# RWKV-style time mixing followed by a six-layer windowed-attention transformer with gated feed-forward

A Trainium2 kernel in raw Bass, and a series of changes to it. Each change is traced through the code, then its result is given.

After the time-mixing phase, the transformer walks 24 items (6 layers by 4 batch entries), each of 4 blocks of 128 positions, as a first item, a `Fori` loop over items 1 to 23 and a closing tail. The sync engine streams each layer's `w_qkv` in 6 chunks through two slots of `w_raw`, and the pool splits each chunk into `w_hi` and `w_lo` and also builds the rotary `tables`. The tensor engine forms projections, scores, attention products and feed-forward products in eight PSUM banks, while the vector and scalar engines normalise, exponentiate and copy results out. A block passes through stages a, b and c, staggered by one step each. Inside the transformer, cross-engine order comes from counting semaphores, most of whose thresholds are computed from the item, block and chunk numbers.

## The inputs

The reference program's inputs, by name, type and shape:

~~~text
L0_attn_x: float32 [4, 512, 128]
L0_attn_W_rvk: float32 [384, 128]
L0_attn_W_out: float32 [128, 128]
L0_attn_time_decay: float32 [128]
L0_attn_time_first: float32 [128]
L0_ffn_Wqkv: float32 [6, 128, 3072]
L0_ffn_q_scale: float32 [6, 64]
L0_ffn_k_scale: float32 [6, 64]
L0_ffn_Wo: float32 [6, 1024, 128]
L0_ffn_ln_g: float32 [6, 128]
L0_ffn_ln_b: float32 [6, 128]
L0_ffn_W1: float32 [6, 128, 682]
L0_ffn_b1: float32 [6, 682]
L0_ffn_W2: float32 [6, 341, 128]
L0_ffn_b2: float32 [6, 128]
~~~

## The kernel

This version passes the check below. Parts that the changes do not touch are left out, as marked.

~~~python
from contextlib import ExitStack
import numpy as np
import concourse.bass as bass
from concourse import mybir
F32 = mybir.dt.float32
F32R = mybir.dt.float32r
BF16 = mybir.dt.bfloat16
I32 = mybir.dt.int32
ALU = mybir.AluOpType
ACT = mybir.ActivationFunctionType
AX = mybir.AxisListType
P = 128
BATCH, SEQ = 4, 512
DEPTH, HEADS, DH, WINDOW = 6, 16, 64, 32
INNER = HEADS * DH
NBLK = SEQ // P
NWIN = P // WINDOW
ITEMS = DEPTH * BATCH
BLOCKS = ITEMS * NBLK
CHUNK = 512
HPC = CHUNK // DH
QK_CHUNKS = 2 * INNER // CHUNK
V_CHUNKS = 2 * (INNER // CHUNK)
CHUNKS = QK_CHUNKS + V_CHUNKS
W_CHUNKS = 3 * INNER // CHUNK
PAIRS = HEADS // 2
DIM_INNER = int(P * 4 * 2 / 3)
HID = [P, P, DIM_INNER - 2 * P]
NHID = len(HID)
QK_SCALE = 8.0
EPS = 1e-5
NEG_BIG = -1e38
MASKED = -1e30
DVE_FIRST, DVE_BODY = 80, 100
def shape_constants():
# ... lines 36 to 60 left out
    return {"ident": ident, "center": center, "rot": rot,
            "mask": np.ascontiguousarray(mask.astype(np.float32))}
def need(eng, sem, value):
    if isinstance(value, int) and value <= 0:
        return
    eng.wait_ge(sem, value)
def rsqrt(eng, seq, x, y, tmp, tmp_i):
    seq(eng.tensor_scalar(tmp_i, x.bitcast(I32), 1, None, ALU.logical_shift_right))
    seq(eng.tensor_scalar(y.bitcast(I32), tmp_i, -1.0, float(0x5F3759DF), ALU.mult, ALU.add))
    for newton in range(3):
        seq(eng.tensor_tensor(tmp, x, y, ALU.mult))
        seq(eng.scalar_tensor_tensor(tmp, tmp, -0.5, y, ALU.mult, ALU.mult))
        last = eng.scalar_tensor_tensor(y, tmp, 1.5, y, ALU.add, ALU.mult)
        if newton < 2:
            seq(last)
    return last
class Chain:
    def __init__(self, eng, sem, base=0):
        self.eng, self.sem, self.count, self.base = eng, sem, 0, base
    def __call__(self, instruction):
        instruction.then_inc(self.sem, 1)
        self.count += 1
        self.eng.wait_ge(self.sem, self.base + self.count)
def build(nc, x, w_rvk, w_out, time_decay, time_first, w_qkv, q_scale, k_scale, w_o, ln_g, ln_b,
          w_1, b_1, w_2, b_2, ident_in, center_in, rot_in, mask_in, out):
    x_res_dram = nc.dram_tensor("x_res_scratch", (P, BATCH, SEQ), F32, kind="Internal").ap()
    with ExitStack() as whole:
        def sb(name, shape, dt=F32, ctx=whole):
            return ctx.enter_context(nc.sbuf_tensor(name, shape, dt))
        def sem(name, ctx=whole):
            return ctx.enter_context(nc.semaphore(name))
        bank = [whole.enter_context(nc.psum_tensor(f"bank{i}", [P, 512], F32)) for i in range(8)]
# ... lines 93 to 108 left out
def time_mixing(nc, sb_, sem_, bank, x, w_rvk, w_out, time_decay, time_first, q_scale, k_scale,
                ln_g, ln_b, b_1, b_2, ident_in, center_in, rot_in, mask_in, ident, center,
                mean_col, x_state, vecs, qk_rows, rot, mask_bf, ident_bf, x_res_dram):
    with ExitStack() as ctx:
        def sb(name, shape, dt=F32):
            return ctx.enter_context(nc.sbuf_tensor("mix_" + name, shape, dt))
        def sem(name):
            return ctx.enter_context(nc.semaphore(name))
# ... lines 117 to 164 left out
        def _(sp):
            sp.dma_start(ident[:], ident_in).then_inc(loaded_x, 16)
            sp.dma_start(x_nat[:], x.rearrange("b (j p) c -> p (b j) c", p=P)).then_inc(loaded_x, 16)
            sp.dma_start(w_rvk_nat[:], w_rvk.rearrange("(j p) c -> p j c", p=P)).then_inc(loaded_w, 16)
            sp.dma_start(w_out_nat[:], w_out).then_inc(loaded_w, 16)
            sp.dma_start(center[:], center_in).then_inc(loaded_w, 16)
            sp.dma_start(decay[:], time_decay.rearrange("(p a) -> p a", a=1)).then_inc(loaded_w, 16)
            sp.dma_start(first[:], time_first.rearrange("(p a) -> p a", a=1)).then_inc(loaded_w, 16)
            sp.dma_start(mask_f[:], mask_in).then_inc(loaded_t, 16)
            sp.dma_start(rot[:], rot_in).then_inc(loaded_t, 16)
            n_t = 2
            h = DH // 2
            for kind, src in ((0, q_scale), (2, k_scale)):
                rows = qk_rows[:, :, kind, :]
                swap = qk_rows[:, :, kind + 1, :]
                for dst, s in ((rows, src), (swap[:, :, 0:h], src[:, h:DH]), (swap[:, :, h:DH], src[:, 0:h])):
                    sp.dma_start(dst, s.rearrange("(o l) d -> o l d", o=1).to_broadcast(
                        [P, DEPTH, s.shape[1]])).then_inc(loaded_t, 16)
                    n_t += 1
            sp.wait_ge(rows_clear, 1)
            for c, src in ((2 * NHID, b_2), (2 * NHID + 1, ln_g), (2 * NHID + 2, ln_b)):
                sp.dma_start(vec_rows[DEPTH * c:DEPTH * (c + 1), :], src).then_inc(loaded_v, 16)
            for part in range(2):
                for j in range(NHID):
                    lo, c = part * DIM_INNER + j * P, part * NHID + j
                    sp.dma_start(vec_rows[DEPTH * c:DEPTH * (c + 1), 0:HID[j]],
                                 b_1[:, lo:lo + HID[j]]).then_inc(loaded_v, 16)
            for b in range(BATCH):
                sp.wait_ge(res_ready, b + 1)
                sp.dma_start(x_res_dram[:, b, :], x_res[:]).then_inc(stored, 16)
            sp.wait_ge(stored, 16 * BATCH)
            sp.wait_ge(loaded_t, 16 * n_t)
        @block.vector
        def _(dve):
# ... lines 199 to 208 left out
            for b in range(BATCH):
# ... lines 210 to 216 left out
                for j in range(NBLK):
                    dve.tensor_scalar(xn[:, j, :], x_nat[:, b * NBLK + j, :], mv[:, j, 0:1],
                                      rstd[:, j:j + 1], ALU.subtract, ALU.mult).then_inc(xn_ready, 1)
                dve.wait_ge(rvk_evac, 3 * b + 3)
                need(dve, e_ready, 2 * b)
# ... lines 222 to 252 left out
                need(dve, bc_ready, b)
                rsqrt(dve, seq, var[:], rstd2[:], nt[:], nti[:]).then_inc(rs_ready, 1)
                dve.wait_ge(bc_ready, b + 1)
                dve.wait_ge(cen_evac, 2 * b + 2)
# ... lines 257 to 262 left out
            dve.wait_ge(v_copied, 1)
            dve.wait_ge(xl_ready, BATCH)
        @block.scalar
        def _(act):
            act.wait_ge(loaded_w, 80)
            act.activation(exp_decay[:], decay[:], ACT.Exp).then_inc(exp_dec, 1)
            act.wait_ge(w_t_ready, 1)
            act.copy(w_rvk_t[:].rearrange("p j c -> p (j c)"), bank[0][:, 0:3 * P]).then_inc(w_t_evac, 1)
            act.copy(w_out_t[:], bank[0][:, 3 * P:4 * P]).then_inc(w_t_evac, 1)
            for b in range(BATCH):
                act.wait_ge(xt_ready, 2 * b + 1)
                act.copy(xn_t[:], bank[0][:]).then_inc(xt_evac, 1)
                act.wait_ge(xt_ready, 2 * b + 2)
                need(act, res_ready, b)
                act.copy(x_t[:], bank[1][:]).then_inc(xt_evac, 1)
                act.wait_ge(rvk_ready, 3 * b + 3)
                need(act, rwkv_ready, b)
                act.activation(er[:], bank[2][:], ACT.Exp, scale=-1.0).then_inc(rvk_evac, 1)
                act.copy(v_s[:], bank[3][:]).then_inc(rvk_evac, 1)
                act.copy(k_s[:], bank[4][:]).then_inc(rvk_evac, 1)
                act.wait_ge(d_ready, 2 * b + 1)
                act.activation(e1[:], d1[:], ACT.Exp).then_inc(e_ready, 1)
                act.wait_ge(d_ready, 2 * b + 2)
                act.activation(e2[:], d2[:], ACT.Exp).then_inc(e_ready, 1)
                act.wait_ge(g_ready, 2 * b + 1)
                act.activation(f1[:], g1[:], ACT.Exp).then_inc(f_ready, 1)
                act.wait_ge(g_ready, 2 * b + 2)
                act.activation(f2[:], g2[:], ACT.Exp).then_inc(f_ready, 1)
                act.wait_ge(cen_ready, b + 1)
                need(act, xl_ready, b)
                act.copy(xc[:], bank[6][:]).then_inc(cen_evac, 1)
                act.activation(xsq[:], bank[6][:], ACT.Square).then_inc(cen_evac, 1)
        @block.tensor
        def _(pe):
            pe.wait_ge(loaded_x, 32)
            pe.wait_ge(loaded_w, 80)
            for j in range(3):
                pe.transpose(bank[0][:, j * P:(j + 1) * P], w_rvk_nat[:, j, :], ident[:])
            pe.transpose(bank[0][:, 3 * P:4 * P], w_out_nat[:], ident[:]).then_inc(w_t_ready, 1)
            pe.wait_ge(w_t_evac, 2)
            for b in range(BATCH):
                pe.wait_ge(xn_ready, 4 * b + 4)
                for j in range(NBLK):
                    mm = pe.transpose(bank[0][:, j * P:(j + 1) * P], xn[:, j, :], ident[:])
                mm.then_inc(xt_ready, 1)
                for j in range(NBLK):
                    mm = pe.transpose(bank[1][:, j * P:(j + 1) * P], x_nat[:, b * NBLK + j, :], ident[:])
                mm.then_inc(xt_ready, 1)
                pe.wait_ge(xt_evac, 2 * b + 1)
                need(pe, xl_ready, b)
                for j in range(3):
                    pe.matmul(bank[2 + j][:], w_rvk_t[:, j, :], xn_t[:], start=True,
                              stop=True).then_inc(rvk_ready, 1)
                pe.wait_ge(rwkv_ready, b + 1)
                pe.matmul(bank[5][:], w_out_t[:], rwkv[:], start=True, stop=True).then_inc(o_ready, 1)
                pe.wait_ge(res_ready, b + 1)
                pe.matmul(bank[6][:], center[:], x_res[:], start=True, stop=True).then_inc(cen_ready, 1)
                pe.wait_ge(cen_evac, 2 * b + 2)
                for j in range(NBLK):
                    mm = pe.matmul(bank[7][:, j:j + 1], xsq[:, j * P:(j + 1) * P], mean_col[:],
                                   start=True, stop=True)
                mm.then_inc(st_ready, 1)
                pe.wait_ge(rs_ready, b + 1)
                for j in range(NBLK):
                    mm = pe.matmul(bank[2][:, j * P:(j + 1) * P],
                                   rstd2[:, j:j + 1].to_broadcast([P, P]), ident[:], start=True, stop=True)
                mm.then_inc(bc_ready, 1)
            pe.wait_ge(loaded_v, 16 * (3 + 2 * NHID))
            n_vec = DEPTH * (2 * NHID + 3)
            pe.transpose(bank[0][:, 0:n_vec], vec_rows[:], ident[0:n_vec, 0:n_vec]).then_inc(v_turned, 1)
def transformer(nc, bank, w_qkv, w_o, w_1, w_2, ident, center, mean_col, x_state, vecs, qk_rows,
                rot, mask_bf, ident_bf, vec_at):
    B1_UP, B1_GATE, B2, LN_G, LN_B = vec_at
    PAD = WINDOW
    NVEC = 2 * NHID + 3
    N_CONST = 6
    with ExitStack() as ctx:
        def sb(name, shape, dt=F32):
            return ctx.enter_context(nc.sbuf_tensor(name, shape, dt))
        def sem(name):
            return ctx.enter_context(nc.semaphore(name))
# ... lines 344 to 375 left out
        chunk_free, qk_evac, exp_ready = sem("chunk_free"), sem("qk_evac"), sem("exp_ready")
        p_evac, o_t_evac = sem("p_evac"), sem("o_t_evac")
        cen_evac, gelu_ready = sem("cen_evac"), sem("gelu_ready")
        xs_ready, rotated, summed, rnorm_ready = (sem(s) for s in ("xs_ready", "rotated", "summed", "rnorm_ready"))
        shifted_ready, o_normed, x1_done, xs2_ready = (sem(s) for s in ("scores_shifted", "o_normed", "x1_done", "xs2_ready"))
        rstd_ready, xn_ready, hidden_ready, x2_done = (sem(s) for s in ("rstd_ready", "xn_ready", "hidden_ready", "x2_done"))
        dve_seq, constants_ready = sem("dve_seq"), sem("constants_ready")
        qk_added, qk_normed, w_split, tables_ready = (sem(s) for s in ("qk_added", "qk_normed", "w_split", "tables_ready"))
        raw_used = sem("raw_used")
        def batch_slot(item):
            if isinstance(item, int):
                return x_state[:, item % BATCH, :]
            return x_state[:, bass.ds(item % BATCH, 1), :].rearrange("p b t -> p (b t)")
        def layer_of(item):
            return item // BATCH
        def steps(item, head, tail, back):
            for t in range(NBLK):
                if t - back >= 0:
                    yield (item, t - back, NBLK * item + t - back) if head else None
                else:
                    yield (item - 1, t - back + NBLK, NBLK * item + t - back) if tail else None
        def run(eng, body):
            body(0, True, False)
            with eng.Fori(1, ITEMS) as item:
                body(item, True, True)
            body(ITEMS, False, True)
        block = ctx.enter_context(nc.Block())
        @block.sync
        def _(sp):
            n_raw = 0
            for layer in range(DEPTH):
                for c in range(W_CHUNKS):
                    if n_raw >= 2:
                        sp.wait_ge(raw_used, n_raw - 1)
                    sp.dma_start(w_raw[:, c % 2, :],
                                 w_qkv[layer, :, c * CHUNK:(c + 1) * CHUNK]).then_inc(raw_loaded[c % 2], 16)
                    n_raw += 1
                    if c == W_CHUNKS - 1:
                        need(sp, x2_done, BATCH * layer)
                        sp.dma_start(w_o_s[:], w_o[layer].rearrange("(p r) n -> r p n", r=P)).then_inc(tail_w_loaded, 16)
                        sp.dma_start(w_1_s[:], w_1[layer]).then_inc(tail_w_loaded, 16)
                        sp.dma_start(w_2_s[:, 0:2, :], w_2[layer, 0:2 * P].rearrange("(j r) n -> r j n", r=P)).then_inc(tail_w_loaded, 16)
                        sp.dma_start(w_2_s[0:HID[2], 2, :], w_2[layer, 2 * P:]).then_inc(tail_w_loaded, 16)
        @block.gpsimd
        def _(pool):
            def raw_arrived(layer, c):
                pool.wait_ge(raw_loaded[c % 2], 16 * (W_CHUNKS // 2) * layer + 16 * (c // 2 + 1))
            def split_weights(layer):
                for c in range(W_CHUNKS):
                    cols = slice(c * CHUNK, (c + 1) * CHUNK)
                    pool.tensor_scalar(w_hi[:, cols], w_raw[:, c % 2, :], 1.0, 0.0, ALU.mult, ALU.add).then_inc(tables_ready, 1)
                    if c + 1 < W_CHUNKS:
                        raw_arrived(layer, c + 1)
                    pool.wait_ge(tables_ready, (W_CHUNKS + 4) * layer + 4 + c + 1)
                    pool.tensor_tensor(w_lo[:, cols], w_raw[:, c % 2, :], w_hi[:, cols].bitcast(F32),
                                       ALU.subtract).then_inc(raw_used, 1)
            def make_tables(layer):
                for kind in range(4):
                    if isinstance(layer, int):
                        dst, row = tables[:, layer % 2, kind, :, :], qk_rows[:, layer, kind, :]
                    else:
                        dst = tables[:, bass.ds(layer % 2, 1), kind, :, :].rearrange("p a t d -> p (a t) d")
                        row = qk_rows[:, bass.ds(layer % DEPTH, 1), kind, :].rearrange("p a d -> p (a d)")
                    pool.tensor_tensor(dst, rot[:, kind, :, :],
                                       row.unsqueeze(1).to_broadcast([P, NBLK, DH]), ALU.mult).then_inc(tables_ready, 1)
            raw_arrived(0, 0)
            make_tables(0)
            split_weights(0)
            pool.wait_ge(raw_used, W_CHUNKS)
            pool.engine_nop().then_inc(w_split, 1)
            def body(item, head, tail):
                for step, now in enumerate(steps(item, head, tail, 0)):
                    if now is None:
                        continue
                    _, t, g = now
                    par = t % 2
                    for c in range(QK_CHUNKS):
                        pool.wait_ge(rotated, QK_CHUNKS * g + c + 1)
                        pool.tensor_tensor(qk[:, par, c, :], qk[:, par, c, :], qk_sin[:, c, :],
                                           ALU.add).then_inc(qk_added, 1)
                    pool.wait_ge(rnorm_ready, g + 1)
                    for c in range(QK_CHUNKS):
                        pool.wait_ge(qk_added, QK_CHUNKS * g + c + 1)
                        view = qk[:, par, c, :].rearrange("p (h d) -> p h d", d=DH)
                        pool.tensor_tensor(view, view, rnorm[:, c * HPC:(c + 1) * HPC].unsqueeze(2)
                                           .to_broadcast([P, HPC, DH]), ALU.mult).then_inc(qk_normed, 1)
                if head:
                    def next_layer(layer):
                        pool.wait_ge(chunk_ready, CHUNKS * NBLK * (item + 1))
                        raw_arrived(layer, 0)
                        make_tables(layer)
                        split_weights(layer)
                        pool.wait_ge(raw_used, W_CHUNKS * (layer + 1))
                    if not isinstance(item, int):
                        with pool.If((item + 1) % BATCH + (item + 1 + 32 - ITEMS) // 32 == 0):
                            next_layer((item + 1) // BATCH)
                        pool.engine_nop().then_inc(w_split, 1)
                    else:
                        pool.engine_nop().then_inc(w_split, 1)
            run(pool, body)
        @block.vector
        def _(dve):
            seq = Chain(dve, dve_seq)
            def make_xs(item, base):
                xb = batch_slot(item)
                half = P // 2
                dve.tensor_copy(xs[0:half, :], xb[0:half, :]).then_inc(dve_seq, 1)
                dve.tensor_copy(xs[half:P, 1:SEQ], xb[half:P, 0:SEQ - 1]).then_inc(dve_seq, 1)
                dve.wait_ge(dve_seq, base + 2)
                dve.tensor_copy(xs_hi[:, PAD:], xs[:]).then_inc(dve_seq, 1)
                dve.wait_ge(dve_seq, base + 3)
                dve.tensor_tensor(xs_lo[:, PAD:], xs[:], xs_hi[:, PAD:].bitcast(F32),
                                  ALU.subtract).then_inc(xs_ready, 1)
            zeros = [xs[:, 0:1], xs_hi[:, 0:PAD].bitcast(F32), xs_lo[:, 0:PAD].bitcast(F32),
                     k_t[:, :, 0:PAD], xs2[:, 0:1]]
            for z in zeros:
                dve.memset(z, 0.0).then_inc(constants_ready, 1)
            dve.memset(v[:, :, :, :, DH:DH + 1], 1.0).then_inc(constants_ready, 1)
            assert len(zeros) + 1 == N_CONST
            dve.wait_ge(constants_ready, N_CONST)
            make_xs(0, 0)
            chained = {}
            def body(item, head, tail):
                seq.count = 0
                first = isinstance(item, int) and item == 0
                seq.base = 3 if first else DVE_FIRST + (item - 1) * DVE_BODY
                stage_a = list(steps(item, head, tail, 0))
                stage_b = list(steps(item, head, tail, 1))
                stage_c = list(steps(item, head, tail, 2))
                for step in range(NBLK):
                    if stage_a[step]:
                        _, t, g = stage_a[step]
                        par = t % 2
                        if t == 0:
                            need(dve, tables_ready, (W_CHUNKS + 4) * layer_of(item) + 4)
                        for c in range(QK_CHUNKS):
                            src = bank[c % 2][:].rearrange("p (h a d) -> p h a d", a=2, d=DH // 2)
                            kind = 2 * (c // 2)
                            def table(k):
                                if isinstance(item, int):
                                    return tables[:, layer_of(item) % 2, k, t, :]
                                return tables[:, bass.ds(layer_of(item) % 2, 1), k, t, :].rearrange("p a d -> p (a d)")
                            dve.wait_ge(chunk_ready, CHUNKS * g + c + 1)
                            need(dve, qk_turned, QK_CHUNKS * (g - 2) + c + 1)
                            dve.tensor_tensor(qk[:, par, c, :].rearrange("p (h d) -> p h d", d=DH),
                                              bank[c % 2][:].rearrange("p (h d) -> p h d", d=DH),
                                              table(kind).unsqueeze(1).to_broadcast([P, HPC, DH]),
                                              ALU.mult).then_inc(dve_seq, 1)
                            seq.count += 1
                            need(dve, qk_added, QK_CHUNKS * (g - 1) + c + 1)
                            dve.tensor_tensor(
# ... lines 527 to 530 left out
                        for c in range(QK_CHUNKS):
                            dve.wait_ge(chunk_free, CHUNKS * g + c + 1)
                            if c == 0:
                                need(dve, qk_normed, QK_CHUNKS * g)
                            dve.tensor_reduce(norm2[:, c * HPC:(c + 1) * HPC],
                                              squares[:, c % 2, :].rearrange("p (h d) -> p h d", d=DH),
                                              AX.X, ALU.add).then_inc(summed, 1)
                        dve.wait_ge(summed, QK_CHUNKS * (g + 1))
                        seq(dve.tensor_scalar(norm2[:], norm2[:], 1e-24, None, ALU.max))
                        rsqrt(dve, seq, norm2[:], rnorm[:], norm_t[:], norm_ti[:]).then_inc(rnorm_ready, 1)
                    if tail and step == 2:
                        m = item - 1
                        if isinstance(m, int):
                            seq(dve.tensor_copy(vec[:], vecs[:, :, layer_of(m)]))
                        else:
                            seq(dve.tensor_copy(vec[:], vecs[:, :, bass.ds(layer_of(m), 1)].rearrange("p c l -> p (c l)")))
                        dve.wait_ge(wo_ready, item)
                        dve.tensor_tensor(x1[:], bank[0][:], batch_slot(m), ALU.add).then_inc(x1_done, 1)
                        dve.wait_ge(x1_done, item)
                        half = P // 2
                        dve.tensor_copy(xs2[0:half, :], x1[0:half, :]).then_inc(xs2_ready, 1)
                        dve.tensor_copy(xs2[half:P, 1:SEQ], x1[half:P, 0:SEQ - 1]).then_inc(xs2_ready, 1)
                    if head and step == NBLK - 1:
                        dve.wait_ge(chunk_ready, CHUNKS * NBLK * (item + 1))
                        make_xs(item + 1, seq.base + seq.count)
                        seq.count += 3
                    if tail and step == NBLK - 1:
                        m = item - 1
                        dve.wait_ge(var_ready, item)
                        seq(dve.tensor_scalar(var[:], bank[0][:, 0:NBLK], EPS, None, ALU.add))
                        rsqrt(dve, seq, var[:], rstd[:], var_t[:], var_ti[:]).then_inc(rstd_ready, 1)
                        dve.wait_ge(rstd_wide, item)
                        dve.wait_ge(cen_evac, 2 * item)
                        seq(dve.scalar_tensor_tensor(xn[:], xc[:], vec[:, LN_G:LN_G + 1], bank[1][:],
                                                     ALU.mult, ALU.mult))
                        dve.tensor_scalar(xn[:], xn[:], vec[:, LN_B:LN_B + 1], None, ALU.add).then_inc(xn_ready, 1)
                    if stage_b[step]:
                        _, t, g = stage_b[step]
# ... lines 569 to 577 left out
                    if stage_c[step]:
                        _, t, g = stage_c[step]
                        for mm in range(2):
                            dve.wait_ge(o_ready, 2 * g + mm + 1)
                            for w in range(2):
                                o_bank = bank[6 + w][:, 0:4 * (DH + 1)].rearrange("p (s d) -> p s d", d=DH + 1)
                                dve.reciprocal(row_sum[:, mm, w, :].unsqueeze(2), o_bank[:, :, DH:DH + 1]).then_inc(dve_seq, 1)
                                seq.count += 1
                            dve.wait_ge(dve_seq, seq.base + seq.count)
                            need(dve, o_turned, 2 * (g - 1) + mm + 1)
                            for w in range(2):
                                o_bank = bank[6 + w][:, 0:4 * (DH + 1)].rearrange("p (s d) -> p s d", d=DH + 1)
                                dve.tensor_tensor(o[:, mm, w, :, :], o_bank[:, :, 0:DH],
                                                  row_sum[:, mm, w, :].unsqueeze(2).to_broadcast([P, 4, DH]),
                                                  ALU.mult).then_inc(o_normed, 1)
                    if tail and step == NBLK - 1:
                        m = item - 1
                        for j in range(NHID):
# ... lines 596 to 598 left out
                            dve.scalar_tensor_tensor(hidden[0:n, j, :], bank[0][0:n, :], vec[0:n, B1_UP + j:B1_UP + j + 1],
                                                     gated[0:n, :], ALU.add, ALU.mult).then_inc(hidden_ready, 1)
                        dve.wait_ge(y_ready, item)
                        dve.scalar_tensor_tensor(batch_slot(m), bank[0][:], vec[:, B2:B2 + 1], x1[:],
                                                 ALU.add, ALU.add).then_inc(x2_done, 1)
                        dve.wait_ge(x2_done, item)
                chained[(head, tail)] = seq.count
            body(0, True, False)
            assert chained[(True, False)] + 3 == DVE_FIRST, chained
            with dve.Fori(1, ITEMS) as item:
                body(item, True, True)
            assert chained[(True, True)] == DVE_BODY, chained
            body(ITEMS, False, True)
        @block.scalar
        def _(act):
            def body(item, head, tail):
                stage_a = list(steps(item, head, tail, 0))
                stage_b = list(steps(item, head, tail, 1))
                stage_c = list(steps(item, head, tail, 2))
                for step in range(NBLK):
                    if stage_a[step]:
                        _, t, g = stage_a[step]
                        for c in range(QK_CHUNKS):
                            act.wait_ge(rotated, QK_CHUNKS * g + c + 1)
                            need(act, summed, QK_CHUNKS * g + c - 1)
                            act.activation(squares[:, c % 2, :], bank[c % 2][:], ACT.Square).then_inc(chunk_free, 1)
                        for c in range(V_CHUNKS):
                            mm, hh = c // 2, c % 2
                            act.wait_ge(chunk_ready, CHUNKS * g + QK_CHUNKS + c + 1)
                            need(act, o_ready, 2 * (g - NBLK) + mm + 1)
                            act.copy(v[:, t, mm, hh * HPC:(hh + 1) * HPC, 0:DH],
                                     bank[c % 2][:].rearrange("p (h d) -> p h d", d=DH)).then_inc(chunk_free, 1)
                    if tail and step == 2:
                        act.wait_ge(cen_ready, item)
                        need(act, xn_ready, item - 1)
                        act.copy(xc[:], bank[1][:]).then_inc(cen_evac, 1)
                        act.activation(xsq[:], bank[1][:], ACT.Square).then_inc(cen_evac, 1)
                    if stage_b[step]:
                        _, t, g = stage_b[step]
                        for c in range(QK_CHUNKS):
                            act.wait_ge(qk_turned, QK_CHUNKS * g + c + 1)
                            need(act, scores_ready, 2 * g)
                            src = bank[2 + c % 2][:].rearrange("p (h d) -> p h d", d=P)
                            pairs = slice(4 * (c % 2), 4 * (c % 2) + 4)
                            dst = q_t[:, pairs, :] if c < 2 else k_t[:, pairs, PAD + P * t:PAD + P * (t + 1)]
                            act.copy(dst, src).then_inc(qk_evac, 1)
                        for r in range(2):
                            act.wait_ge(shifted_ready, 2 * g + r + 1)
                            act.activation(probs[:, t % 2, r, :], probs[:, t % 2, r, :], ACT.Exp,
                                           scale=QK_SCALE).then_inc(exp_ready, 1)
                    if stage_c[step]:
                        _, t, g = stage_c[step]
                        for r in range(2):
                            act.wait_ge(p_turned, 2 * g + r + 1)
                            need(act, o_ready, 2 * g)
                            act.copy(p_t[:, r, :, :], bank[2 + r][:].rearrange("p (s q) -> p s q", q=P)).then_inc(p_evac, 1)
                        for mm in range(2):
                            act.wait_ge(o_turned, 2 * g + mm + 1)
                            if t == 0 and mm == 0:
                                need(act, wo_ready, item)
                            for w in range(2):
                                cols = P * t + WINDOW * (2 * w + mm)
                                inst = act.copy(o_t[:, :, cols:cols + WINDOW],
                                                bank[2 + mm][:, 256 * w:256 * (w + 1)].rearrange("p (a q) -> p a q", q=WINDOW))
                                inst.then_inc(o_t_evac, 1)
                    if tail and step == NBLK - 1:
                        m = item - 1
                        for j in range(NHID):
                            n = HID[j]
                            act.wait_ge(gate_ready, NHID * m + j + 1)
                            need(act, hidden_ready, NHID * m + j)
                            act.activation(gated[0:n, :], bank[1][0:n, :], ACT.Gelu,
                                           bias=vec[0:n, B1_GATE + j:B1_GATE + j + 1]).then_inc(gelu_ready, 1)
            run(act, body)
        @block.tensor
        def _(pe):
            def product3(dst, l_hi, l_lo, r_hi, r_lo):
                pe.matmul(dst, l_hi, r_hi, start=True, stop=False)
                pe.matmul(dst, l_hi, r_lo, start=False, stop=False)
                return pe.matmul(dst, l_lo, r_hi, start=False, stop=True)
            def body(item, head, tail):
                stage_a = list(steps(item, head, tail, 0))
                stage_b = list(steps(item, head, tail, 1))
                stage_c = list(steps(item, head, tail, 2))
                blocks_a = lambda step: NBLK * item + step + 1 if head else NBLK * item
                for step in range(NBLK):
                    if stage_a[step]:
                        _, t, g = stage_a[step]
                        if t == 0:
                            pe.wait_ge(xs_ready, item + 1)
                            pe.wait_ge(w_split, item + 1)
                            if isinstance(item, int):
                                pe.wait_ge(constants_ready, N_CONST)
                            need(pe, x2_done, item - 1)
                        if t == NBLK - 1 and tail:
                            pe.wait_ge(x1_done, item)
                            pe.wait_ge(cen_evac, 2 * item)
                        for c in range(CHUNKS):
                            need(pe, chunk_free, CHUNKS * g + c - 1)
                            if c < QK_CHUNKS:
                                at, wc = PAD + P * t, c
# ... lines 700 to 704 left out
                            cols = slice(wc * CHUNK, (wc + 1) * CHUNK)
                            product3(bank[c % 2][:], l_hi, l_lo, w_hi[:, cols], w_lo[:, cols]).then_inc(chunk_ready, 1)
                    if tail and step == 2:
                        pe.wait_ge(tail_w_loaded, 64 * (layer_of(item - 1) + 1))
                        pe.wait_ge(o_t_evac, 4 * NBLK * item)
                        pe.wait_ge(chunk_free, CHUNKS * blocks_a(step))
                        for p in range(PAIRS):
                            mm = pe.matmul(bank[0][:], w_o_s[:, p, :], o_t[:, p, :], start=(p == 0), stop=(p == PAIRS - 1))
                        mm.then_inc(wo_ready, 1)
                        pe.wait_ge(xs2_ready, 2 * item)
                        pe.matmul(bank[1][:], center[:], xs2[:], start=True, stop=True).then_inc(cen_ready, 1)
                    if tail and step == NBLK - 1:
                        pe.wait_ge(cen_evac, 2 * item)
                        pe.wait_ge(chunk_free, CHUNKS * blocks_a(step))
                        for j in range(NBLK):
                            mm = pe.matmul(bank[0][:, j:j + 1], xsq[:, j * P:(j + 1) * P], mean_col[:], start=True, stop=True)
                        mm.then_inc(var_ready, 1)
                        pe.wait_ge(rstd_ready, item)
                        for j in range(NBLK):
                            mm = pe.matmul(bank[1][:, j * P:(j + 1) * P], rstd[:, j:j + 1].to_broadcast([P, P]), ident[:],
                                           start=True, stop=True)
                        mm.then_inc(rstd_wide, 1)
                    if stage_b[step]:
# ... lines 728 to 740 left out
                        for r in range(2):
# ... lines 742 to 744 left out
                            for s in range(2):
                                for slot in range(NWIN):
                                    w = 2 * (slot % 2) + slot // 2
                                    for h in range(4):
# ... lines 749 to 751 left out
                                        mm = pe.matmul(
                                            s_bank[WINDOW * h:WINDOW * (h + 1), col:col + 2 * WINDOW],
                                            q_t[row, pair, WINDOW * w:WINDOW * (w + 1)],
                                            k_t[row, pair, P * t + WINDOW * w:P * t + WINDOW * w + 2 * WINDOW],
                                            start=False, stop=True, skip_group_check=True)
                            mm.then_inc(scores_ready, 1)
                    if stage_c[step]:
# ... lines 759 to 765 left out
                                pe.wait_ge(o_t_evac, 4 * g)
                            for j in range(4):
                                mm = pe.transpose(bank[2 + r][:, j * P:(j + 1) * P],
                                                  probs[:, t % 2, r, j * P:(j + 1) * P], ident[:])
                            mm.then_inc(p_turned, 1)
                        for m in range(2):
                            pe.wait_ge(constants_ready, N_CONST)
                            pe.wait_ge(p_evac, 2 * (g + 1))
                            if m == 0:
                                need(pe, o_normed, 4 * g)
                            for w in range(2):
                                row = slice(2 * WINDOW * w, 2 * WINDOW * (w + 1))
                                for s in range(2):
                                    for r in range(2):
                                        for h in range(4):
                                            head_no = 8 * s + 2 * h + r
                                            quad = 2 * s + r
                                            mm = pe.matmul(
                                                bank[6 + w][WINDOW * h:WINDOW * (h + 1), quad * (DH + 1):(quad + 1) * (DH + 1)],
                                                p_t[row, r, 2 * s + m, WINDOW * h:WINDOW * (h + 1)],
                                                v[row, t, m, head_no, :], start=True, stop=True)
                            mm.then_inc(o_ready, 1)
                            pe.wait_ge(o_normed, 4 * g + 2 * m + 2)
                            for w in range(2):
                                for s in range(2):
                                    mm = pe.transpose(bank[2 + m][:, (2 * w + s) * P:(2 * w + s + 1) * P],
                                                      o[:, m, w, 2 * s:2 * s + 2, :].rearrange("p r d -> p (r d)"), ident[:])
                            mm.then_inc(o_turned, 1)
                    if tail and step == NBLK - 1:
                        pe.wait_ge(xn_ready, item)
                        for j in range(NHID):
                            need(pe, hidden_ready, NHID * (item - 1) + j)
                            n = HID[j]
                            gate = DIM_INNER + j * P
                            pe.matmul(bank[1][0:n, :], w_1_s[:, gate:gate + n], xn[:], start=True, stop=True).then_inc(gate_ready, 1)
                            pe.matmul(bank[0][0:n, :], w_1_s[:, j * P:j * P + n], xn[:], start=True, stop=True).then_inc(up_ready, 1)
                        pe.wait_ge(hidden_ready, NHID * item)
                        for j in range(NHID):
                            n = HID[j]
                            mm = pe.matmul(bank[0][:], w_2_s[0:n, j, :], hidden[0:n, j, :], start=(j == 0), stop=(j == NHID - 1))
                        mm.then_inc(y_ready, 1)
            run(pe, body)
def finish(nc, bank, ident, x_state, x_res_dram, out):
    with ExitStack() as ctx:
        x_res = ctx.enter_context(nc.sbuf_tensor("f_x_res", [P, BATCH, SEQ], F32))
        total = ctx.enter_context(nc.sbuf_tensor("f_total", [P, BATCH, SEQ], F32))
        o_nat = ctx.enter_context(nc.sbuf_tensor("f_o_nat", [P, BATCH, NBLK, P], F32))
        loaded, added, turned, copied, stored = (ctx.enter_context(nc.semaphore(s)) for s in (
# ... lines 814 to 816 left out
        def _(sp):
            for b in range(BATCH):
                sp.dma_start(x_res[:, b, :], x_res_dram[:, b, :]).then_inc(loaded, 16)
            for b in range(BATCH):
                sp.wait_ge(copied, b + 1)
                sp.dma_start(out[b].rearrange("(j p) c -> p j c", p=P), o_nat[:, b, :, :]).then_inc(stored, 16)
            sp.wait_ge(stored, 16 * BATCH)
        @block.vector
        def _(dve):
            dve.wait_ge(loaded, 16 * BATCH)
            for b in range(BATCH):
                dve.tensor_tensor(total[:, b, :], x_res[:, b, :], x_state[:, b, :], ALU.add).then_inc(added, 1)
        @block.tensor
        def _(pe):
            for b in range(BATCH):
                pe.wait_ge(added, b + 1)
                for j in range(NBLK):
                    mm = pe.transpose(bank[b][:, j * P:(j + 1) * P], total[:, b, j * P:(j + 1) * P], ident[:])
                mm.then_inc(turned, 1)
        @block.scalar
        def _(act):
            for b in range(BATCH):
                act.wait_ge(turned, b + 1)
                act.copy(o_nat[:, b, :, :].rearrange("p j c -> p (j c)"), bank[b][:]).then_inc(copied, 1)
_INS = ["L0_attn_x", "L0_attn_W_rvk", "L0_attn_W_out", "L0_attn_time_decay", "L0_attn_time_first",
        "L0_ffn_Wqkv", "L0_ffn_q_scale", "L0_ffn_k_scale", "L0_ffn_Wo", "L0_ffn_ln_g", "L0_ffn_ln_b",
        "L0_ffn_W1", "L0_ffn_b1", "L0_ffn_W2", "L0_ffn_b2"]
def kernel(**inputs):
# ... lines 845 to 854 left out
    for name, a in arrays.items():
        args.append(nc.dram_tensor(name, a.shape, _mybir.dt.from_np(a.dtype), kind="ExternalInput").ap())
    args.append(nc.dram_tensor("out_0", (BATCH, SEQ, P), F32, kind="ExternalOutput").ap())
# ... lines 858 to 861 left out
~~~

## The check

Each version is built for the chip and then run in the instruction-level simulator with its race detector on. The run must end, and the outputs must be finite and agree with the reference within bounds. A version can fail by a data race (a PSUM bank conflict among them), a semaphore race, a deadlock, NaN or inf, wrong values, a read of memory that it has not written, or a refusal by the build. The simulator fills memory that was never written with NaN and refuses most reads of bytes that still belong to an earlier tile.

## Change 1, to the kernel above

~~~diff
--- before.py
+++ after.py
@@ -394,11 +394,16 @@
                     yield (item, t - back, NBLK * item + t - back) if head else None
                 else:
                     yield (item - 1, t - back + NBLK, NBLK * item + t - back) if tail else None
-        def run(eng, body):
+        def both_kinds(body):
             body(0, True, False)
+            return lambda eng: run_rest(eng, body)
+        def run_rest(eng, body):
             with eng.Fori(1, ITEMS) as item:
                 body(item, True, True)
             body(ITEMS, False, True)
+        def run(eng, body):
+            body(0, True, False)
+            run_rest(eng, body)
         block = ctx.enter_context(nc.Block())
         @block.sync
         def _(sp):
@@ -438,7 +443,6 @@
                         row = qk_rows[:, bass.ds(layer % DEPTH, 1), kind, :].rearrange("p a d -> p (a d)")
                     pool.tensor_tensor(dst, rot[:, kind, :, :],
                                        row.unsqueeze(1).to_broadcast([P, NBLK, DH]), ALU.mult).then_inc(tables_ready, 1)
-            raw_arrived(0, 0)
             make_tables(0)
             split_weights(0)
             pool.wait_ge(raw_used, W_CHUNKS)
@@ -461,9 +465,8 @@
                                            .to_broadcast([P, HPC, DH]), ALU.mult).then_inc(qk_normed, 1)
                 if head:
                     def next_layer(layer):
+                        make_tables(layer)
                         pool.wait_ge(chunk_ready, CHUNKS * NBLK * (item + 1))
-                        raw_arrived(layer, 0)
-                        make_tables(layer)
                         split_weights(layer)
                         pool.wait_ge(raw_used, W_CHUNKS * (layer + 1))
                     if not isinstance(item, int):
@@ -494,7 +497,8 @@
             assert len(zeros) + 1 == N_CONST
             dve.wait_ge(constants_ready, N_CONST)
             make_xs(0, 0)
-            chained = {}
+            START, HEAD_SEQ, TAIL_SEQ = 3, NBLK * 12 + NBLK * (2 + 1) * 0 + 3, 0
+            per = {"head": None, "tail": None}
             def body(item, head, tail):
                 seq.count = 0
                 first = isinstance(item, int) and item == 0
@@ -551,9 +555,11 @@
                         dve.tensor_copy(xs2[0:half, :], x1[0:half, :]).then_inc(xs2_ready, 1)
                         dve.tensor_copy(xs2[half:P, 1:SEQ], x1[half:P, 0:SEQ - 1]).then_inc(xs2_ready, 1)
                     if head and step == NBLK - 1:
-                        dve.wait_ge(chunk_ready, CHUNKS * NBLK * (item + 1))
-                        make_xs(item + 1, seq.base + seq.count)
-                        seq.count += 3
+                        def next_xs():
+                            dve.wait_ge(chunk_ready, CHUNKS * NBLK * (item + 1))
+                            make_xs(item + 1, seq.base + seq.count)
+                            seq.count += 3
+                        next_xs()
                     if tail and step == NBLK - 1:
                         m = item - 1
                         dve.wait_ge(var_ready, item)
@@ -602,12 +608,12 @@
                         dve.scalar_tensor_tensor(batch_slot(m), bank[0][:], vec[:, B2:B2 + 1], x1[:],
                                                  ALU.add, ALU.add).then_inc(x2_done, 1)
                         dve.wait_ge(x2_done, item)
-                chained[(head, tail)] = seq.count
+                per[(head, tail)] = seq.count
             body(0, True, False)
-            assert chained[(True, False)] + 3 == DVE_FIRST, chained
+            assert per[(True, False)] + 3 == DVE_FIRST, per
             with dve.Fori(1, ITEMS) as item:
                 body(item, True, True)
-            assert chained[(True, True)] == DVE_BODY, chained
+            assert per[(True, True)] == DVE_BODY, per
             body(ITEMS, False, True)
         @block.scalar
         def _(act):
@@ -655,7 +661,7 @@
                         for mm in range(2):
                             act.wait_ge(o_turned, 2 * g + mm + 1)
                             if t == 0 and mm == 0:
-                                need(act, wo_ready, item)
+                                need(act, wo_ready, item_of(g, item))
                             for w in range(2):
                                 cols = P * t + WINDOW * (2 * w + mm)
                                 inst = act.copy(o_t[:, :, cols:cols + WINDOW],
@@ -669,6 +675,8 @@
                             need(act, hidden_ready, NHID * m + j)
                             act.activation(gated[0:n, :], bank[1][0:n, :], ACT.Gelu,
                                            bias=vec[0:n, B1_GATE + j:B1_GATE + j + 1]).then_inc(gelu_ready, 1)
+            def item_of(g, item):
+                return item
             run(act, body)
         @block.tensor
         def _(pe):
@@ -770,9 +778,9 @@
                             mm.then_inc(p_turned, 1)
                         for m in range(2):
                             pe.wait_ge(constants_ready, N_CONST)
-                            pe.wait_ge(p_evac, 2 * (g + 1))
                             if m == 0:
-                                need(pe, o_normed, 4 * g)
+                                pe.wait_ge(p_evac, 2 * (g + 1))
+                            need(pe, o_normed, 4 * g + 2 * m)
                             for w in range(2):
                                 row = slice(2 * WINDOW * w, 2 * WINDOW * (w + 1))
                                 for s in range(2):
@@ -785,7 +793,9 @@
                                                 p_t[row, r, 2 * s + m, WINDOW * h:WINDOW * (h + 1)],
                                                 v[row, t, m, head_no, :], start=True, stop=True)
                             mm.then_inc(o_ready, 1)
+                        for m in range(2):
                             pe.wait_ge(o_normed, 4 * g + 2 * m + 2)
+                            need(pe, p_evac, 2 * (g + 1))
                             for w in range(2):
                                 for s in range(2):
                                     mm = pe.transpose(bank[2 + m][:, (2 * w + s) * P:(2 * w + s + 1) * P],
~~~

The change drops the two `raw_arrived(..., 0)` calls, moves `make_tables` ahead of the `chunk_ready` wait, issues both `o_ready` products before the transposes on the tensor engine, and wraps or renames some helpers. Two things are to be checked: whether `bank[6]` and `bank[7]` are rewritten only after their `o_normed` reads, and whether chunk 0 of each layer has landed in `w_raw` before `split_weights` reads it.

In stage c the tensor engine writes product `m` into `bank[6 + w]` and raises `o_ready`. The vector engine takes two reciprocals, waits on `dve_seq`, then issues two multiplies that each add 1 to `o_normed`, 4 per block. `need(pe, o_normed, 4 * g + 2 * m)` asks for 4g before product 0, every read of the previous block, and 4g + 2 before product 1, every read of product 0. That place holds.

The sync engine fills slot 0 of `w_raw` by DMA and adds 16 to `raw_loaded[0]`. With `raw_arrived(0, 0)` gone, the pool runs `make_tables(0)`, which contains no wait, and enters `split_weights(0)`. At c = 0 its `tensor_scalar` reads `w_raw[:, 0, :]` at once. The following `raw_arrived(layer, c + 1)` names chunk 1, so it waits on `raw_loaded[1]`; `raw_loaded[0]` is first waited on during c = 1, at 32, for chunk 2.

Nothing orders the DMA write of chunk 0 before this read. Later layers lose the same wait, but layer 0 is met first: a data race on `w_raw`.

Verdict: it fails with a data race.

Result: the version failed with a data race.

~~~text
RaceCondition: Single-core race (core 0)
READ(w_raw) without proper synchronization with prior op WRITE(w_raw) that updates raw_loaded0 to 16, but this READ only waited on raw_loaded0 >= 0. The prior op is SDMA packets on HWDGE queue of SP (qSPDynamicHW) engines 0,1,2,3,4,5,6,7,8,9,10,11,12,13,14,15 (#28 on engine 0).
Prior Instruction I-784 :  SP DMACopy out=[dt.float32@w_raw_set:[[1024, 128], [1, 512]]] in=[dt.float32@in_L0_ffn_Wqkv_set:[[3072, 128], [1, 512]]] queue=qSPDynamicHW mode=Copy oob_is_err=True cce_op=AluOpType.bypass single_packet=False ant_dge_precooked=True  update:S[raw_loaded0]+=16
[cut]
~~~

## Change 2, to the kernel above

~~~diff
--- before.py
+++ after.py
@@ -423,9 +423,8 @@
             def split_weights(layer):
                 for c in range(W_CHUNKS):
                     cols = slice(c * CHUNK, (c + 1) * CHUNK)
+                    pool.wait_ge(raw_loaded[c % 2], 16 * (W_CHUNKS // 2) * layer + 16 * (c // 2 + 1))
                     pool.tensor_scalar(w_hi[:, cols], w_raw[:, c % 2, :], 1.0, 0.0, ALU.mult, ALU.add).then_inc(tables_ready, 1)
-                    if c + 1 < W_CHUNKS:
-                        raw_arrived(layer, c + 1)
                     pool.wait_ge(tables_ready, (W_CHUNKS + 4) * layer + 4 + c + 1)
                     pool.tensor_tensor(w_lo[:, cols], w_raw[:, c % 2, :], w_hi[:, cols].bitcast(F32),
                                        ALU.subtract).then_inc(raw_used, 1)
~~~

The change makes `split_weights` wait on `raw_loaded` at the start of every chunk instead of waiting for the following chunk midway through the current one. Two things are to be checked: whether each `raw_loaded[c % 2]` threshold is reached only once chunk `c` is wholly in `w_raw`, and whether the `raw_used` waits on the sync engine keep a slot from being refilled before both reads of it finish.

Each layer loads 6 chunks, 3 into each slot, and every load adds 16 to its slot's semaphore. Chunk `c` of a layer is load number 3 * layer + c // 2 + 1 on that semaphore, and the new wait asks for 48 * layer + 16 * (c // 2 + 1), exactly that many loads. The Trainium skill's DMA page says that only the full 16 means all data landed, and that two transfers in flight on one semaphore blur the count. Here load n (`n_raw`, from 2 on) starts after `raw_used` reaches n - 1, so load n - 2 into the same slot has already been awaited and consumed. Each threshold therefore means a whole chunk, and both reads of it follow the wait.

For load n the sync engine runs `sp.wait_ge(raw_used, n_raw - 1)`. The increment that gives n - 1 is on the `w_lo` subtraction of chunk n - 2. That subtraction is issued behind the `tables_ready` wait, which counts the `tensor_scalar` of the same chunk. Both reads are over before the refill. The pool waits for chunk `c` only after issuing both operations on chunk c - 1, and the load of chunk `c` waits on `raw_used` for no more than chunk c - 2 consumed, so the `raw_loaded` and `raw_used` waits form no circle between them.

Verdict: it passes the check.

Result: the version passed the check.

## Change 3, to the kernel above

~~~diff
--- before.py
+++ after.py
@@ -770,9 +770,9 @@
                             mm.then_inc(p_turned, 1)
                         for m in range(2):
                             pe.wait_ge(constants_ready, N_CONST)
-                            pe.wait_ge(p_evac, 2 * (g + 1))
                             if m == 0:
-                                need(pe, o_normed, 4 * g)
+                                pe.wait_ge(p_evac, 2 * (g + 1))
+                            need(pe, o_normed, 4 * g + 2 * m)
                             for w in range(2):
                                 row = slice(2 * WINDOW * w, 2 * WINDOW * (w + 1))
                                 for s in range(2):
@@ -785,7 +785,9 @@
                                                 p_t[row, r, 2 * s + m, WINDOW * h:WINDOW * (h + 1)],
                                                 v[row, t, m, head_no, :], start=True, stop=True)
                             mm.then_inc(o_ready, 1)
+                        for m in range(2):
                             pe.wait_ge(o_normed, 4 * g + 2 * m + 2)
+                            need(pe, p_evac, 2 * (g + 1))
                             for w in range(2):
                                 for s in range(2):
                                     mm = pe.transpose(bank[2 + m][:, (2 * w + s) * P:(2 * w + s + 1) * P],
~~~

The change issues both `o_ready` products of a block before either group of transposes of `o`, and adjusts the `p_evac` and `o_normed` waits to match. Two things are to be checked: whether the second product enters `bank[6]` and `bank[7]` only after the vector engine has read the first, and whether the transposes enter `bank[2 + m]` only after its earlier contents are copied out.

Product 0 of block g raises `o_ready` to 2g + 1. The vector engine then takes two reciprocals of `bank[6]` and `bank[7]`, waits for them on `dve_seq`, and issues two multiplies that bring `o_normed` to 4g + 2. Product 1 stands behind `need(pe, o_normed, 4 * g + 2 * m)`, which for m = 1 is 4g + 2, so every read of product 0 is finished. Those multiplies wait on `o_turned` only up to 2(g - 1) + 1, a transpose group of the previous block, so the new order closes no circle.

The earlier contents of `bank[2]` and `bank[3]` are the transposed `probs`, which the scalar engine copies to `p_t`, adding 2 to `p_evac` per block. The tensor engine waits for 2(g + 1) before product 0, so both banks are copied out and both halves of `p_t` serve product 1 too. Until the transposes it writes only `bank[6 + w]`. The transposes repeat that wait and ask for 4g + 2m + 2 of `o_normed`, so `o[:, m]` is complete when it is read.

Verdict: it passes the check.

Result: the version passed the check.

## Change 4, on top of change 3

~~~diff
--- before.py
+++ after.py
@@ -688,7 +688,7 @@
                             pe.wait_ge(xs_ready, item + 1)
                             pe.wait_ge(w_split, item + 1)
                             if isinstance(item, int):
-                                pe.wait_ge(constants_ready, N_CONST)
+                                pe.wait_ge(constants_ready, 6)
                             need(pe, x2_done, item - 1)
                         if t == NBLK - 1 and tail:
                             pe.wait_ge(x1_done, item)
@@ -769,7 +769,6 @@
                                                   probs[:, t % 2, r, j * P:(j + 1) * P], ident[:])
                             mm.then_inc(p_turned, 1)
                         for m in range(2):
-                            pe.wait_ge(constants_ready, N_CONST)
                             if m == 0:
                                 pe.wait_ge(p_evac, 2 * (g + 1))
                             need(pe, o_normed, 4 * g + 2 * m)
~~~

The change writes the tensor engine's first `constants_ready` threshold as a literal 6 and removes the wait on that semaphore before the products that read `v`. Two things are to be checked: whether the wait left in item 0 precedes every tensor-engine read of the ones column of `v`, and whether 6 is the count at which all the memsets have completed.

In `body(0, True, False)` the tensor engine meets stage a at step 0 with t = 0, and item 0 is a Python integer, so it waits on `constants_ready` there. Stage c uses `steps(item, head, tail, 2)` with no tail in item 0, so its first block comes at step 2. The products that read `v[row, t, m, head_no, :]` are thus behind that wait in the tensor engine's own stream, in this item and in all later ones. The scalar engine's copies write only columns `0:DH` of `v`, so the column set to 1.0 never changes afterwards and needs no second wait.

The list `zeros` has five views, of `xs`, `xs_hi`, `xs_lo`, `k_t` and `xs2`, and each memset adds 1. The memset of `v[:, :, :, :, DH:DH + 1]` adds the sixth. Nothing else printed raises `constants_ready`, so 6 means that all six have completed, and `N_CONST` is itself 6. The preceding `xs_ready` wait says the same again, since `make_xs(0, 0)` follows the vector engine's own wait for `N_CONST`.

Verdict: it passes the check.

Result: the version passed the check.

## Change 5, on top of change 2

~~~diff
--- before.py
+++ after.py
@@ -394,11 +394,16 @@
                     yield (item, t - back, NBLK * item + t - back) if head else None
                 else:
                     yield (item - 1, t - back + NBLK, NBLK * item + t - back) if tail else None
-        def run(eng, body):
+        def both_kinds(body):
             body(0, True, False)
+            return lambda eng: run_rest(eng, body)
+        def run_rest(eng, body):
             with eng.Fori(1, ITEMS) as item:
                 body(item, True, True)
             body(ITEMS, False, True)
+        def run(eng, body):
+            body(0, True, False)
+            run_rest(eng, body)
         block = ctx.enter_context(nc.Block())
         @block.sync
         def _(sp):
@@ -418,8 +423,6 @@
                         sp.dma_start(w_2_s[0:HID[2], 2, :], w_2[layer, 2 * P:]).then_inc(tail_w_loaded, 16)
         @block.gpsimd
         def _(pool):
-            def raw_arrived(layer, c):
-                pool.wait_ge(raw_loaded[c % 2], 16 * (W_CHUNKS // 2) * layer + 16 * (c // 2 + 1))
             def split_weights(layer):
                 for c in range(W_CHUNKS):
                     cols = slice(c * CHUNK, (c + 1) * CHUNK)
@@ -437,7 +440,6 @@
                         row = qk_rows[:, bass.ds(layer % DEPTH, 1), kind, :].rearrange("p a d -> p (a d)")
                     pool.tensor_tensor(dst, rot[:, kind, :, :],
                                        row.unsqueeze(1).to_broadcast([P, NBLK, DH]), ALU.mult).then_inc(tables_ready, 1)
-            raw_arrived(0, 0)
             make_tables(0)
             split_weights(0)
             pool.wait_ge(raw_used, W_CHUNKS)
@@ -460,9 +462,8 @@
                                            .to_broadcast([P, HPC, DH]), ALU.mult).then_inc(qk_normed, 1)
                 if head:
                     def next_layer(layer):
+                        make_tables(layer)
                         pool.wait_ge(chunk_ready, CHUNKS * NBLK * (item + 1))
-                        raw_arrived(layer, 0)
-                        make_tables(layer)
                         split_weights(layer)
                         pool.wait_ge(raw_used, W_CHUNKS * (layer + 1))
                     if not isinstance(item, int):
@@ -493,7 +494,8 @@
             assert len(zeros) + 1 == N_CONST
             dve.wait_ge(constants_ready, N_CONST)
             make_xs(0, 0)
-            chained = {}
+            START, HEAD_SEQ, TAIL_SEQ = 3, NBLK * 12 + NBLK * (2 + 1) * 0 + 3, 0
+            per = {"head": None, "tail": None}
             def body(item, head, tail):
                 seq.count = 0
                 first = isinstance(item, int) and item == 0
@@ -550,9 +552,11 @@
                         dve.tensor_copy(xs2[0:half, :], x1[0:half, :]).then_inc(xs2_ready, 1)
                         dve.tensor_copy(xs2[half:P, 1:SEQ], x1[half:P, 0:SEQ - 1]).then_inc(xs2_ready, 1)
                     if head and step == NBLK - 1:
-                        dve.wait_ge(chunk_ready, CHUNKS * NBLK * (item + 1))
-                        make_xs(item + 1, seq.base + seq.count)
-                        seq.count += 3
+                        def next_xs():
+                            dve.wait_ge(chunk_ready, CHUNKS * NBLK * (item + 1))
+                            make_xs(item + 1, seq.base + seq.count)
+                            seq.count += 3
+                        next_xs()
                     if tail and step == NBLK - 1:
                         m = item - 1
                         dve.wait_ge(var_ready, item)
@@ -601,12 +605,12 @@
                         dve.scalar_tensor_tensor(batch_slot(m), bank[0][:], vec[:, B2:B2 + 1], x1[:],
                                                  ALU.add, ALU.add).then_inc(x2_done, 1)
                         dve.wait_ge(x2_done, item)
-                chained[(head, tail)] = seq.count
+                per[(head, tail)] = seq.count
             body(0, True, False)
-            assert chained[(True, False)] + 3 == DVE_FIRST, chained
+            assert per[(True, False)] + 3 == DVE_FIRST, per
             with dve.Fori(1, ITEMS) as item:
                 body(item, True, True)
-            assert chained[(True, True)] == DVE_BODY, chained
+            assert per[(True, True)] == DVE_BODY, per
             body(ITEMS, False, True)
         @block.scalar
         def _(act):
@@ -654,7 +658,7 @@
                         for mm in range(2):
                             act.wait_ge(o_turned, 2 * g + mm + 1)
                             if t == 0 and mm == 0:
-                                need(act, wo_ready, item)
+                                need(act, wo_ready, item_of(g, item))
                             for w in range(2):
                                 cols = P * t + WINDOW * (2 * w + mm)
                                 inst = act.copy(o_t[:, :, cols:cols + WINDOW],
@@ -668,6 +672,8 @@
                             need(act, hidden_ready, NHID * m + j)
                             act.activation(gated[0:n, :], bank[1][0:n, :], ACT.Gelu,
                                            bias=vec[0:n, B1_GATE + j:B1_GATE + j + 1]).then_inc(gelu_ready, 1)
+            def item_of(g, item):
+                return item
             run(act, body)
         @block.tensor
         def _(pe):
~~~

The change removes `raw_arrived` and its remaining calls, runs `make_tables` before the `chunk_ready` wait in `next_layer`, and wraps or renames several helpers. Two things are to be checked: whether the `raw_loaded` wait inside `split_weights` covers chunk 0 of every layer, and whether the vector engine has finished with the slot of `tables` that `make_tables` overwrites.

`split_weights` in the version it starts from begins every chunk with a `raw_loaded[c % 2]` wait. At c = 0 the threshold is 48 * layer + 16, and each layer adds 3 * 16 = 48 to that semaphore, so it is met only by that layer's own chunk 0. The removed `raw_arrived(0, 0)` and `raw_arrived(layer, 0)` asked for the same numbers, and `make_tables` does not read `w_raw`. Every chunk stays covered.

`next_layer` runs at items 3, 7, 11, 15 and 19, where `layer` is (item + 1) // 4 and the item in hand still belongs to layer - 1. From layer 2 on, the slot `layer % 2` was last read for layer - 2, whose last item lies four items back; for layer 1 nothing has read it yet. Before `make_tables`, the pool has waited on `rotated` and `rnorm_ready` for all four blocks of the current item, and the vector engine reaches those blocks only after finishing layer - 2. The current item reads the other slot. The weights stay behind the `chunk_ready` wait, and `tables_ready` still counts four tables before six chunks.

`item_of` is defined before `run(act, body)` and returns `item`.

Verdict: it passes the check.

Result: the version passed the check.
